# A change to a kernel

A Trainium2 kernel in raw Bass. Each change is traced through the code before it is run; then its result is given, and at the end why.

## The inputs

From the reference program:

~~~python
kernel_name = 'mk_sandwich_d1_jaxref_r4_64e541'
~~~

The reference program's inputs, by name, type and shape:

~~~text
L0_attn_x: float32 [2, 2048, 256]
L0_attn_Wq: float32 [256, 256]
L0_attn_Wk: float32 [256, 256]
L0_attn_Wv: float32 [256, 256]
L0_attn_Wo: float32 [256, 256]
L0_attn_q_norm_w: float32 [16]
L0_attn_k_norm_w: float32 [16]
L0_ffn_w1_w: float32 [1024, 256]
L0_ffn_w1_s: float32 [1024]
L0_ffn_w2_w: float32 [1024, 256]
L0_ffn_w2_s: float32 [1024]
L0_ffn_h1_w: float32 [1024, 1024]
L0_ffn_h1_s: float32 [1024]
L0_ffn_h2_w: float32 [1024, 1024]
L0_ffn_h2_s: float32 [1024]
L0_ffn_w3_w: float32 [256, 1024]
L0_ffn_w3_s: float32 [256]
~~~

## The kernel

This version passes the check below. Parts that the changes do not touch are left out, as marked.

~~~python
from contextlib import ExitStack
import numpy as np
import concourse.bass as bass
from concourse import mybir
F32 = mybir.dt.float32
F32R = mybir.dt.float32r
I32 = mybir.dt.int32
ALU = mybir.AluOpType
ACT = mybir.ActivationFunctionType
AX = mybir.AxisListType
P = 128
B, T, D = 2, 2048, 256
H, HD = 16, 16
HID = 1024
NT = B * T // P
# ... lines 16 to 18 left out
QH = 4
NU = B * H // QH
QW = 512
NQT = T // QW
# ... lines 23 to 26 left out
STRIP = 32
# ... lines 28 to 30 left out
TG = 4
NG = NT // TG
# ... lines 33 to 35 left out
W_ONE = NU - 1
# ... lines 37 to 41 left out
        self.nc, self.at = nc, start
# ... lines 43 to 46 left out
def at(it, per, n):
    return it * per + n
# ... lines 49 to 51 left out
def wait_apart(eng, passed, sem, value):
    eng.wait_ge(sem, value)
    eng.sem_inc(passed, 1)
class Chain:
    def __init__(self, eng, passed, sem, base=0):
        self.eng, self.passed, self.sem, self.base, self.n = eng, passed, sem, base, 0
# ... lines 58 to 67 left out
def peeled(eng, n, body):
    body(0, True, False)
    with eng.Fori(1, n - 1) as it:
        body(it, False, False)
    body(n - 1, False, True)
def score_banks():
    out = []
    for qt in reversed(range(NQT)):
# ... lines 76 to 89 left out
    for qt, banks in score_banks():
# ... lines 91 to 97 left out
def in_turn(banks):
    out = []
    for k in range(2):
        for n, (items, _) in enumerate(banks):
            out += [(n, item) for item in items[k:k + 1]]
    return out
GROUPS = score_groups()
# ... lines 105 to 109 left out
HAS_TRI = [any(tri for _, tri in banks) for _, banks, _ in GROUPS]
NMASK = sum(HAS_TRI)
FIRST = {}
for _i, (_qt, _banks, _) in enumerate(GROUPS):
    for _items, _ in _banks:
        FIRST.setdefault(_items[0][0] // KPQ, _i)
LAST = {qt: i for i, (qt, _, ends) in enumerate(GROUPS) if ends}
def build(nc, x, wq, wk, wv, wo, qw, kw, cos, sin, wffn, w1s, w2s, h1s, h2s, w3s, out):
# ... lines 118 to 123 left out
    with ExitStack() as top:
        g = Shared()
        g.passed = top.enter_context(nc.semaphore("passed"))
# ... lines 127 to 129 left out
        arena = Arena(nc, -(-nc.sbuf_base // 32) * 32)
        g.ident = arena("ident", [P, P])
        g.qk_small = arena("qk_small", [P, 1], I32)
        g.w_exact = arena("w_exact", [P, 1], I32)
        g.w_diff = arena("w_diff", [P, W_CHUNKS])
        g.ones = arena("ones", [P, 1])
        g.worst = arena("worst", [P, 1])
        weights_at = arena.at
        work_at = weights_at + W_CHUNKS * W_CHUNK * 4
        g.Wr = Arena(nc, weights_at)("Wr", [P, W_CHUNKS, W_CHUNK], F32R)
        g.Wf = Arena(nc, weights_at)("Wf", [P, W_CHUNKS, W_CHUNK])
# ... lines 141 to 143 left out
        g.V = work("V", [P, TPB, QH, STRIP])
        second_at = work.at + NU // B * TPB * QH * HD * 4
        g.vres = work("vres", [P, NU, TPB, QH * HD])
# ... lines 147 to 151 left out
        after = Arena(nc, weights_at + W_CHUNKS * W_CHUNK * 4)
# ... lines 153 to 160 left out
        g.mv = after("mv_ffn", [P, 3, TG, 2])
        g.sd = after("sd", [P, 3, TG])
        g.rs = after("rs", [P, 3, TG])
# ... lines 164 to 167 left out
def prep(nc, g, low, high, x, wq, wk, wv, qw, kw, cos, sin, qk_parts, v_second):
    ident, vres, passed = g.ident, g.vres, g.passed
    with ExitStack() as ctx:
        s_ = high
        def ps(name, shape):
            return ctx.enter_context(nc.psum_tensor(name, shape, F32))
        def sem(name):
            return ctx.enter_context(nc.semaphore(name))
# ... lines 176 to 185 left out
        mv = s_("mv", [P, NT // 2, 2])
# ... lines 187 to 214 left out
        pads_ready = sem("pads_ready")
# ... lines 216 to 218 left out
        rstd_ready = sem("rstd_ready")
        norm_ready = sem("norm_ready")
        var_ready = sem("var_ready")
        std_ready = sem("std_ready")
# ... lines 223 to 239 left out
        with nc.Block() as block:
            @block.sync
            def _(sp):
                for s in range(2):
                    sp.nop().then_inc(parts_out[s], 64)
# ... lines 245 to 255 left out
                def parts(it):
                    for s in range(2):
                        for part, (buf, ready) in enumerate(((hi, hi_ready), (lo, lo_ready))):
                            sp.wait_ge(ready, at(it, TG, 2 * s + 2))
                            for qk in range(2):
                                dst = qk_parts[part, qk, it // (NG // B)].rearrange("(c p) t -> p c t", p=P)[
                                    :, :, bass.ds((it % (NG // B)) * TG * P + 2 * s * P, 2 * P)]
                                sp.dma_start(dst, buf[:, s, 2 * qk:2 * qk + 2, :].bitcast(F32)).then_inc(
                                    parts_out[s], 16)
                with sp.Fori(0, NG // B) as it:
                    parts(it)
                for s in range(2):
                    sp.wait_ge(parts_out[s], (NG // B + 1) * 64)
                for i, piece in enumerate(reversed(range(NQT))):
                    load_pair_piece(sp, qk_parts, g.QT, g.KT, 0, piece, g.kq_in[piece])
                    it = NG // B + i
# ... lines 272 to 274 left out
                    sp.dma_start(v_second.rearrange("u p k e -> p u k e")[:, :, keys],
                                 vres[:, H // QH:NU, keys]).then_inc(v_out, 16)
            @block.gpsimd
            def _(pool):
                pool.memset(ident[:], 0.0).then_inc(ident_ready, 1)
                pool.memset(eps[:, 0:1], LN_EPS).then_inc(eps_ready, 1)
                pool.memset(eps[:, 1:2], RMS_EPS).then_inc(eps_ready, 1)
                pool.wait_ge(ident_ready, 1)
                pool.affine_select(out=ident[:], in_=ident[:], compare_op=ALU.not_equal, fill=1.0, base=0,
                                   pattern=[[-1, P]], channel_multiplier=1).then_inc(ident_ready, 1)
                pool.memset(g.V[:], 1.0).then_inc(pads_ready, 1)
                def body(it, first, last):
                    for j in range(TG):
                        s = j % 2
                        pool.wait_ge(rb_ready, at(it, TG, j + 1))
                        pool.tensor_tensor(rc[:, s, :], ra[:, s, :], rb[:, s, :], ALU.add).then_inc(rc_ready, 1)
                        pool.wait_ge(rc_ready, at(it, TG, j + 1))
                        pool.wait_ge(ri_ready, at(it, TG, j + 1))
                        wait(pool, tq_ready, at(it, TG, j - 1))
                        pool.tensor_tensor(rd[:, s, :].rearrange("p (g d) -> p g d", d=HD),
                                           rc[:, s, :].rearrange("p (g d) -> p g d", d=HD),
                                           ri[:, s, :].unsqueeze(2).to_broadcast([P, 2 * H, HD]),
                                           ALU.mult).then_inc(rd_ready, 1)
                peeled(pool, NG, body)
            @block.scalar
            def _(act):
                def half_std(half):
                    ts = slice(2 * half * TG, 2 * (half + 1) * TG)
                    act.wait_ge(var_ready, half + 1)
                    nc.scalar.activation(std[:, ts], mv[:, ts, 1], ACT.Sqrt, bias=eps[:, 0:1]).then_inc(std_ready, 1)
# ... lines 305 to 321 left out
                def body(it, first, last, stats_ahead):
                    for j in range(TG):
                        s = j % 2
                        if j == TG - 2 and not last:
                            act.wait_ge(norm_ready, it + 1 if first or stats_ahead else it)
                        if not (last and j >= TG - 2):
                            put_xn(*ahead(it, j + 2))
                        if not (last and j == TG - 1):
                            put_xnT(*ahead(it, j + 1))
                        act.wait_ge(qkv_ready, at(it, TG, j + 1))
                        wait(act, ms_ready, at(it, TG, j - 1))
                        nc.scalar.activation(sq[:, s, :], p_qk[s][:], ACT.Square).then_inc(sq_ready, 1)
                        nc.scalar.copy(
                            vres[:, bass.ds((it // (NG // B)) * (H // QH), H // QH),
                                 (it % (NG // B)) * TG + j, :],
                            p_v[s][:].rearrange("p (u e) -> p u e", e=QH * HD)).then_inc(v_ready, 1)
                        act.wait_ge(ms_ready, at(it, TG, j + 1))
                        wait(act, ri_ready, at(it, TG, j - 1))
                        nc.scalar.activation(rms[:, s, :], ms[:, s, :], ACT.Sqrt, bias=eps[:, 1:2],
                                             scale=1.0 / HD).then_inc(rms_ready, 1)
                        if stats_ahead and j == 2:
                            act.wait_ge(var_ready, it + 2)
                            nc.scalar.activation(g_std[:], g_mv[:, :, 1], ACT.Sqrt, bias=eps[:, 0:1]).then_inc(std_ready, 1)
                        if not (first and j < 2):
                            put_hi(*ahead(it, j - 2))
# ... lines 347 to 352 left out
                with act.Fori(1, NG - 3) as it:
                    body(it, False, False, True)
                with act.Fori(NG - 3, NG - 1) as it:
                    body(it, False, False, False)
                body(NG - 1, False, True, False)
                put_hi(NG - 1, TG - 2)
                put_hi(NG - 1, TG - 1)
            @block.vector
            def _(dve):
                step = Chain(dve, passed, dve_step)
                def half_stats(half):
# ... lines 364 to 368 left out
                    for t in range(ts.start, ts.stop):
                        step.add(nc.vector.bn_aggr(mv[:, t, :], stats[:, t, :]))
                    step.join()
                    dve.nop().then_inc(var_ready, 1)
                    dve.wait_ge(std_ready, half + 1)
                    step(nc.vector.reciprocal(rstd[:, ts], std[:, ts]))
                    nc.vector.scalar_tensor_tensor(out=nmr[:, ts], in0=mv[:, ts, 0], scalar=-1.0, in1=rstd[:, ts],
                                                   op0=ALU.mult, op1=ALU.mult).then_inc(norm_ready, 1)
                half_stats(0)
                dve.wait_ge(tab_in, 64)
                step(nc.vector.tensor_scalar(nw[:, 0, :], nw_raw[:, 0, :], HD ** -0.5, None, ALU.mult))
                step(nc.vector.tensor_copy(nw[:, 1, :], nw_raw[:, 1, :]))
                half = HD // 2
                for qk in range(2):
                    for a in range(2):
                        own = nw[:, qk, a * half:(a + 1) * half].unsqueeze(1).to_broadcast([P, TPB, half])
                        other = nw[:, qk, (1 - a) * half:(2 - a) * half].unsqueeze(1).to_broadcast([P, TPB, half])
                        dst = slice(a * half, (a + 1) * half)
                        step(nc.vector.tensor_tensor(T1[:, :, qk, dst], C[:], own, ALU.mult))
                        step(nc.vector.scalar_tensor_tensor(out=T2[:, :, qk, dst], in0=S[:],
                                                            scalar=1.0 if a else -1.0, in1=other,
                                                            op0=ALU.mult, op1=ALU.mult))
                half_stats(1)
                step(nc.vector.tensor_reduce(w_max[:], nw[:], AX.X, ALU.max, apply_absolute_value=True))
                step(nc.vector.tensor_tensor(w_prod[:], w_max[:, 0:1], w_max[:, 1:2], ALU.mult))
# ... lines 394 to 401 left out
                def group_stats(it, j):
# ... lines 403 to 405 left out
                    elif j == 2:
# ... lines 407 to 410 left out
                        dve.nop().then_inc(var_ready, 1)
                    else:
                        ts = bass.ds((it + 3) * TG, TG)
                        dve.wait_ge(std_ready, it + 2)
                        nc.vector.reciprocal(rstd[:, ts], g_std[:]).then_inc(rstd_ready, 1)
                        wait_apart(dve, passed, rstd_ready, it)
                        nc.vector.scalar_tensor_tensor(out=nmr[:, ts], in0=g_mv[:, :, 0], scalar=-1.0, in1=rstd[:, ts],
                                                       op0=ALU.mult, op1=ALU.mult).then_inc(norm_ready, 1)
                        wait_apart(dve, passed, norm_ready, it + 2)
                def body(it, first, last, stats_ahead):
                    for j in range(TG):
# ... lines 422 to 424 left out
                        pos = (it % (NG // B)) * TG + j
# ... lines 426 to 434 left out
                        nc.vector.tensor_tensor(ra4, qk4, T1[:, pos].unsqueeze(2).to_broadcast([P, 2, H, HD]),
                                                ALU.mult)
                        for a in range(2):
                            ins = nc.vector.tensor_tensor(
                                rb4[:, :, :, a * half:(a + 1) * half], qk4[:, :, :, (1 - a) * half:(2 - a) * half],
                                T2[:, pos, :, a * half:(a + 1) * half].unsqueeze(2).to_broadcast([P, 2, H, half]),
                                ALU.mult)
# ... lines 442 to 444 left out
                        nc.vector.reciprocal(ri[:, s, :], rms[:, s, :]).then_inc(ri_ready, 1)
                        if not (first and j < 2):
# ... lines 447 to 450 left out
                with dve.Fori(1, NG - 3) as it:
                    body(it, False, False, True)
                with dve.Fori(NG - 3, NG - 1) as it:
                    body(it, False, False, False)
                body(NG - 1, False, True, False)
                put_lo(NG - 1, TG - 2)
                put_lo(NG - 1, TG - 1)
            @block.tensor
            def _(pe):
# ... lines 460 to 474 left out
                def body(it, first, last):
                    for j in range(TG):
                        s = j % 2
                        if not (last and j == TG - 1):
                            turn_x(*ahead(it, j + 1))
                        pe.wait_ge(xnT_ready, at(it, TG, j + 1))
                        wait(pe, rb_ready, at(it, TG, j - 1))
                        for c in range(DC):
                            pe.matmul(p_qk[s][:], xnT[:, s, c, :], W[:, c, 0:2 * D], start=(c == 0),
                                      stop=(c == DC - 1))
                        wait(pe, v_ready, at(it, TG, j - 1))
                        for c in range(DC):
                            ins = pe.matmul(p_v[s][:], xnT[:, s, c, :], W[:, c, 2 * D:3 * D], start=(c == 0),
                                            stop=(c == DC - 1))
                        ins.then_inc(qkv_ready, 1)
                        if not (first and j < 2):
                            turn_qk(*ahead(it, j - 2))
                turn_x(0, 0)
                pe.wait_ge(w_in, 48)
                peeled(pe, NG, body)
                turn_qk(NG - 1, TG - 2)
                turn_qk(NG - 1, TG - 1)
def wait_prep_out(eng, g):
    for s in range(2):
        eng.wait_ge(g.parts_out[s], (NG + 1) * 64)
# ... lines 500 to 521 left out
def unbounded_attention(nc, g, s_, high, qk_parts, neg_max, attn_t):
    ident, passed, V, vres = g.ident, g.passed, g.V, g.vres
    with ExitStack() as ctx:
        def sem(name):
            return ctx.enter_context(nc.semaphore(name))
# ... lines 527 to 555 left out
        den_ready = sem("den_u")
        rden_ready = sem("rden_u")
# ... lines 558 to 564 left out
        cuts = [kb >= KPQ * qt for qt, kb, _, _ in items]
# ... lines 566 to 569 left out
        with nc.Block() as block:
            @block.sync
            def _(sp):
                with unbounded(sp):
                    wait_prep_out(sp, g)
                    sp.nop().then_inc(fin_out, QH * 16)
                    for piece in range(NQT):
                        load_quad_piece(sp, qk_parts, QS, KS, 0, piece, loaded)
                    with sp.Fori(0, NU) as u:
# ... lines 579 to 586 left out
                        for qt in range(NQT):
                            wait_apart(sp, passed, fin_ready, at(u, NQT, qt + 2))
                            for h in range(QH):
                                sp.dma_start(attn_t[0, b].rearrange("(q h d) t -> q h d t", h=QH, d=HD)[
                                    quad, h, :, qt * QW:(qt + 1) * QW],
                                    o_fin[h * STRIP:h * STRIP + HD, :]).then_inc(fin_out, 16)
                        wait_apart(sp, passed, used, at(u, NI, NI))
                        for piece in range(NQT):
                            load_quad_piece(sp, qk_parts, QS, KS, (u + 1) % NU, piece, loaded)
                    sp.wait_ge(fin_out, (NU * NQT + 1) * QH * 16)
                    sp.wait_ge(loaded, (NU + 1) * NLOAD)
            @block.gpsimd
            def _(pool):
                with unbounded(pool):
                    pool.memset(future_f[:], 0.0).then_inc(consts, 1)
                    pool.wait_ge(consts, 1)
                    pool.affine_select(out=future_f[:], in_=future_f[:], compare_op=ALU.is_ge, fill=MASKED, base=0,
                                       pattern=[[-1, P]], channel_multiplier=1).then_inc(consts, 1)
                    pool.wait_ge(consts, 2)
                    wait_prep_out(pool, g)
                    pool.memset(KS[PARTS:ROWS].bitcast(F32), 1.0).then_inc(ones_ready, 1)
                    with pool.Fori(0, NU) as u:
                        pool.wait_ge(rows_ready, at(u, NR, NR))
                        nc.gpsimd.tensor_copy(V[:, :, :, 0:HD], vres[:, bass.ds(u, 1)].rearrange(
                            "p o k (h d) -> p (o k) h d", d=HD)).then_inc(v_ready, 1)
                        n = 0
                        for i, cut in enumerate(cuts):
                            if cut:
                                n += 1
                                pool.wait_ge(prob_ready, at(u, NI, i + 1))
                                nc.gpsimd.affine_select(out=prob[:, 0:P], in_=prob[:, 0:P], compare_op=ALU.is_ge,
                                                        fill=0.0, base=0, pattern=[[1, P]],
                                                        channel_multiplier=-1).then_inc(cut_ready, 2)
                        pool.wait_ge(used, at(u, NI, NI))
            @block.scalar
            def _(act):
                with unbounded(act):
                    with act.Fori(0, NU) as u:
                        for i, (qt, kb, h, q0) in enumerate(items):
                            act.wait_ge(score_ready, at(u, NI, i + 1))
                            nc.scalar.activation(prob[:, 0:QW - q0], p_one[:, 0:QW - q0],
                                                 ACT.Exp).then_inc(prob_ready, 1)
            @block.tensor
            def _(pe):
                with unbounded(pe):
                    pe.wait_ge(consts_r, 2)
                    pe.wait_ge(ones_ready, 1)
                    with pe.Fori(0, NU) as u:
# ... lines 635 to 653 left out
                        for i, (qt, kb, h, q0) in enumerate(items):
# ... lines 655 to 664 left out
                            pe.matmul(p_out[h * STRIP:(h + 1) * STRIP, q0:QW], V[:, kb, h, :], prob[:, 0:w],
# ... lines 666 to 668 left out
            @block.vector
            def _(dve):
                with unbounded(dve):
# ... lines 672 to 674 left out
                    dve.nop().then_inc(mx_ready, 2)
                    dve.nop().then_inc(raw_ready, 1)
                    dve.nop().then_inc(fin_ready, 1)
                    with dve.Fori(0, NU) as u:
# ... lines 679 to 684 left out
                        nc.vector.tensor_scalar(neg[:], p_s[0][0:NR, 0:P], -1.0, None, ALU.mult).then_inc(neg_ready, 1)
                        dve.wait_ge(neg_out, at(u, 16, 16))
                        for qt in range(NQT):
# ... lines 688 to 691 left out
                            nc.vector.stream_shuffle(o_den[:], o_raw[:], [HD] * STRIP).then_inc(den_ready, 1)
                            wait_apart(dve, passed, den_ready, at(u, NQT, qt + 1))
                            nc.vector.reciprocal(o_den[:], o_den[:]).then_inc(rden_ready, 1)
                            wait_apart(dve, passed, rden_ready, at(u, NQT, qt + 1))
                            dve.wait_ge(fin_out, at(u, NQT * QH * 16, (qt + 1) * QH * 16))
                            nc.vector.tensor_tensor(o_fin[:], o_raw[:], o_den[:], ALU.mult).then_inc(fin_ready, 1)
def attention(nc, g, s_, x, wo, wffn, w1s, w2s, h1s, h2s, w3s, qk_parts, v_second, attn_t):
    QT, KT, V, vres, kq_in, staged, passed = g.QT, g.KT, g.V, g.vres, g.kq_in, g.staged, g.passed
    with ExitStack() as ctx:
# ... lines 701 to 707 stand in the diff
        p_o = [ctx.enter_context(nc.psum_tensor(f"p_o{i}", [P, QW], F32)) for i in range(2)]
        w_in = sem("w_staged")
# ... lines 710 to 719 left out
        den_ready = sem("den_ready")
        rden_ready = sem("rden_ready")
        o_ready = sem("o_ready")
        o_out = [sem(f"o_out{i}") for i in range(2)]
        NDMA = 16 * 16
        first = mix_first(nc, g, ctx, x, wo, w1s, w2s, h1s, h2s, w3s, attn_t,
                          [p_s[0][:, 0:QW], p_s[0][:, QW:2 * QW]], p_s[1][:, 0:1])
        with nc.Block() as block:
            @block.sync
            def _(sp):
                for s in range(2):
                    sp.nop().then_inc(o_out[s], 64)
                wait_prep_out(sp, g)
                def body(u, last, load_v=False, two=False):
                    b, quad = u // (H // QH), u % (H // QH)
                    if not last:
                        wait_apart(sp, passed, w_step, at(u, 3, 3))
                        if two:
                            wait_apart(sp, passed, w_two_step, at(u, 3, 3))
                        sp.dma_start(staged[:], wffn[u]).then_inc(w_in, 16)
                    for i, piece in enumerate(reversed(range(NQT))):
                        if not last:
                            wait_apart(sp, passed, scores_ready, at(u, NGR, LAST[piece] + 1))
                            load_pair_piece(sp, qk_parts, QT, KT, u + 1, piece, kq_in[piece])
# ... lines 744 to 750 stand in the diff
                                o_norm[i % 2][h * STRIP:h * STRIP + HD, :]).then_inc(o_out[i % 2], 16)
                    if load_v:
                        wait_apart(sp, passed, v_in, at(u, NQT, NQT))
                        sp.dma_start(vres[:, u], v_second[u]).then_inc(v_loaded, 16)
# ... lines 755 to 757 left out
                with sp.Fori(W_TWO, NU - 1) as u:
                    body(u, False)
                body(NU - 1, True)
                first.sync(sp)
                for s in range(2):
                    sp.wait_ge(o_out[s], (NU * NQT // 2 + 1) * 64)
            @block.gpsimd
            def _(pool):
# ... lines 766 to 771 left out
                def mask(buf, kinds):
                    b0 = 0
                    while b0 < len(kinds):
# ... lines 775 to 779 left out
                        elif tri:
                            v = buf[:, b0 * QW:m * QW].rearrange("p (a c) -> p a c", c=P)[
                                :, 0:tri[1] // P + 1:tri[1] // P, :]
                        if tri:
                            ins = nc.gpsimd.affine_select(out=v, in_=v, compare_op=ALU.is_ge, fill=0.0, base=0,
                                                          pattern=[[0, v.shape[1]], [1, P]],
# ... lines 786 to 791 stand in the diff
                        if HAS_TRI[i]:
                            n += 1
                            wait_apart(pool, passed, probs_ready, at(u, NGR, i + 1 + NSB))
                            mask(probs[i % NPB], [tuple(tri) for _, tri in banks]).then_inc(masked, 1)
                            if not HAS_TRI[(i + 1) % NGR] or GROUPS[(i + 1) % NGR][0] != qt:
                                if not first and qt == NQT - 1:
                                    wait_apart(pool, passed, probs_used, at(u, NGR, NPB))
                                    put_v(u, 0)
                                if not last and qt < NQT - 1:
                                    wait_apart(pool, passed, probs_used, at(u, NGR, LAST[qt + 1] + 1 + NPB))
# ... lines 802 to 813 stand in the diff
                act.nop().then_inc(probs_ready, NSB)
                with act.Fori(0, NU) as u:
                    for i, (qt, banks, ends) in enumerate(GROUPS):
                        n = len(banks) * QW
                        act.wait_ge(scores_ready, at(u, NGR, i + 1))
                        act.wait_ge(probs_used, at(u, NGR, i + 1))
                        nc.scalar.activation(probs[i % NPB][:, 0:n], p_s[i % NSB][:, 0:n],
                                             ACT.Exp).then_inc(probs_ready, 1)
                act.wait_ge(scores_ready, NU * NGR)
                for s in range(2):
                    act.wait_ge(o_out[s], (NU // B * NQT // 2 + 1) * 64)
                first.scalar(act)
            @block.tensor
            def _(pe):
                pe.nop().then_inc(probs_used, NPB)
                def scores(u, i):
                    qt, banks, _ = GROUPS[i]
# ... lines 831 to 841 left out
                def values(u, i):
# ... lines 843 to 846 left out
                    if qt == NQT - 1:
                        piece = min(kb for items, _ in banks for kb, *_ in items) // KPQ
# ... lines 849 to 852 left out
                    for n, (items, _) in enumerate(banks):
                        for kb, h, q0, w, c in items:
                            ins = pe.matmul(p_o[order % 2][h * STRIP:(h + 1) * STRIP, q0:q0 + w],
# ... lines 856 to 859 left out
                def body(u, first, last):
                    for i in range(0, NGR, 2):
                        for k in range(i, i + 2):
                            if k + NSB < NGR:
                                scores(u, k + NSB)
                            elif not last:
                                scores(u + 1, k + NSB - NGR)
                        for k in range(i, i + 2):
                            if k >= LAG:
                                values(u, k - LAG)
                            elif not first:
                                values(u - 1, NGR + k - LAG)
                for i in range(NSB):
                    scores(0, i)
                peeled(pe, NU, body)
                for i in range(LAG):
                    values(NU - 1, NGR - LAG + i)
                pe.wait_ge(probs_ready, NU * NGR + NSB)
                first.tensor(pe)
# ... lines 879 to 884 stand in the diff
                def round_weights(u, loaded, step, chunk):
                    wait_apart(dve, passed, loaded, at(u, 16, 16))
# ... lines 887 to 891 left out
                    nc.vector.tensor_reduce(g.w_diff[:, bass.ds(chunk, 1)], staged[:], AX.X, ALU.max,
                                            apply_absolute_value=True).then_inc(step, 1)
# ... lines 894 to 907 stand in the diff
                            round_weights(u, w_two_in, w_two_step, W_ONE + u)
                with dve.Fori(0, W_TWO) as u:
                    body(u, True, True)
                with dve.Fori(W_TWO, NU - 1) as u:
                    body(u, True, False)
                body(NU - 1, False, False)
                dve.wait_ge(w_step, 3 * W_ONE + 3)
                dve.wait_ge(w_two_step, 3 * W_TWO + 3)
                first.vector(dve)
def which_attention(eng, g):
    return eng.value_load(g.qk_small[0:1, 0:1], min_val=0, max_val=1)
def load_at(eng, g, attn_t, which, turn, landed):
    eng.dma_start(g.at_in[:], attn_t[bass.ds(which, 1), turn // (NG // B)].rearrange("o (c p) t -> (o p) c t", p=P)[
        :, :, bass.ds((turn % (NG // B)) * QW, QW)]).then_inc(landed, 16)
def load_x(eng, g, x, turn, landed):
    eng.dma_start(g.x_in[:], x.rearrange("(g t p) d -> g p t d", t=TG, p=P)[turn]).then_inc(landed, 16)
# ... lines 924 to 940 left out
def split_xf(nc, dve, g, b, bank, ready, before):
    hi, lo = by_token(g.xs[:, 0], b), by_token(g.xs[:, 1], b)
    nc.vector.tensor_copy(hi, bank_tokens(bank)).then_inc(ready, 1)
    dve.wait_ge(ready, before + 1)
    nc.vector.tensor_tensor(lo, bank_tokens(bank), hi.bitcast(F32), ALU.subtract).then_inc(ready, 1)
def ln_stats(nc, g, step, n, tile, var_ready):
# ... lines 947 to 949 left out
    for j in range(TG):
# ... lines 951 to 963 stand in the diff
        return ctx.enter_context(nc.semaphore(name))
# ... lines 965 to 971 left out
    summed = sem("summed")
# ... lines 973 to 979 stand in the diff
            sp.dma_start(g.S[:, i, :], w).then_inc(s_in, 16)
        sp.dma_start(g.S3[:], w3s.partition_broadcast(P)).then_inc(s_in, 16)
        sp.wait_ge(s_in, 5 * 16)
    def tensor(pe):
# ... lines 984 to 989 left out
        pe.wait_ge(step_m, MIX_STEPS)
# ... lines 991 to 1003 stand in the diff
            return banks[j // 2][:, (j % 2) * D:(j % 2 + 1) * D]
        def x2(j):
            return g.x2[:, 0, j]
# ... lines 1007 to 1013 stand in the diff
        step(nc.vector.tensor_tensor(g.x2[:, 0], g.x2[:, 0], g.x_in[:], ALU.add))
        assert step.n == MIX_X2
# ... lines 1016 to 1022 stand in the diff
            dve.wait_ge(xt_ready, b + 1)
# ... lines 1024 to 1027 left out
def ffn(nc, g, s_, wffn, x, attn_t, out):
    passed, S, S3, xfT, xs, x2 = g.passed, g.S, g.S3, g.xfT, g.xs, g.x2
    with ExitStack() as ctx:
        def sem(name):
            return ctx.enter_context(nc.semaphore(name))
# ... lines 1033 to 1043 left out
        USES = 2 * HC + HC + HC + TG
# ... lines 1045 to 1056 left out
        parts_ready = sem("parts_ready")
        y_ready = sem("y3_ready")
# ... lines 1059 to 1072 stand in the diff
            flat = Wx[:].rearrange("p q e -> p (q e)")
            cut, mats = 0, []
# ... lines 1075 to 1085 left out
        with nc.Block() as block:
            @block.sync
            def _(sp):
                sp.nop().then_inc(out_done, 16)
                which = which_attention(sp, g)
                load_at(sp, g, attn_t, which, 1, at_in)
                load_x(sp, g, x, 1, x_in)
                with sp.If(sp.value_load(g.w_exact[0:1, 0:1], min_val=0, max_val=1) == 0):
                    for i in range(W_CHUNKS):
                        sp.dma_start(g.Wf[:, i, :], wffn[i]).then_inc(w_in, 16)
                    sp.wait_ge(w_in, W_CHUNKS * 16)
                def store(turn):
                    sp.dma_start(ov[turn], ob[:]).then_inc(out_done, 16)
                def body(it, first, last):
                    if not last:
                        wait_apart(sp, passed, y_made, at(it, TG, TG))
                        load_at(sp, g, attn_t, which, (it + 2) % NG, at_in)
                    if not first:
                        wait_apart(sp, passed, ob_ready, it)
                        store(it - 1)
                    if not last:
                        wait_apart(sp, passed, step_m, at(it, MIX_STEPS, MIX_X2))
                        load_x(sp, g, x, (it + 2) % NG, x_in)
                peeled(sp, NG, body)
                sp.wait_ge(ob_ready, NG)
                store(NG - 1)
                sp.wait_ge(out_done, (NG + 1) * 16)
                sp.wait_ge(at_in, NG * 16)
                sp.wait_ge(x_in, NG * 16)
            @block.tensor
            def _(pe):
                def wait_read(it, n):
                    turn, n = (0, n) if n >= 0 else (-1, n + USES)
                    if n >= 4 * HC:
                        pe.wait_ge(y_ready, at(it, TG, TG + TG * turn + n - 4 * HC + 1))
                    elif n >= 2 * HC:
                        pe.wait_ge(h23_ready, at(it, 2 * HC, 2 * HC + 2 * HC * turn + n - 2 * HC + 1))
                    elif n % 2:
# ... lines 1124 to 1126 left out
                def program(exact):
# ... lines 1128 to 1131 left out
                    def body(it, first, last):
# ... lines 1133 to 1158 left out
                        if not last:
                            pe.wait_ge(at_in, at(it, 16, 16))
                            project(pe, g, p_mix, y_made)
                        for layer, (W, src_s, src) in enumerate(((H1, ha_s, ha), (H2, hb_s, hb))):
                            if layer == 1 and not last:
                                wait_apart(pe, passed, step_m, at(it, MIX_STEPS, MIX_STEPS))
# ... lines 1165 to 1184 left out
                    peeled(pe, NG, body)
                by_weights(pe, program)
# ... lines 1187 to 1195 stand in the diff
                            n = 2 * m
                            act.wait_ge(pe_ready, at(it, USES, n + 1))
# ... lines 1198 to 1209 stand in the diff
                                k = (layer - 1) * HC + m
                                act.wait_ge(pe_ready, at(it, USES, n + 1))
                                if exact:
                                    act.wait_ge(parts_ready, at(it, NPARTS, 2 * k + 2))
                                dst = temp[k % N_TEMP][:] if exact else whole_out[:, m, :]
# ... lines 1215 to 1222 stand in the diff
                dve.nop().then_inc(y_ready, TG)
                dve.nop().then_inc(parts_ready, 2 * N_TEMP)
# ... lines 1225 to 1230 left out
                def y_tile(j):
                    return y[:, j]
# ... lines 1233 to 1239 stand in the diff
                    dve.wait_ge(out_done, at(turn, 16, 16))
                    nc.vector.tensor_tensor(ob[:], y[:], x2[:, turn % 2], ALU.add).then_inc(ob_ready, 1)
                    wait_apart(dve, passed, ob_ready, turn + 1)
                def tail_start(turn):
                    step = Chain(dve, passed, step_f, at(turn, LN_STEPS, 0))
                    wait_apart(dve, passed, y_ready, at(turn, TG, 2 * TG))
                    ln_stats(nc, g, step, 2, y_tile, var_f)
                    return step
                def program(exact):
                    if exact:
                        dve.nop().then_inc(xs_ready, 2 * DC)
# ... lines 1251 to 1253 left out
                    def body(it, first, last):
                        for m in range(HC):
# ... lines 1256 to 1261 left out
                            nc.vector.scalar_tensor_tensor(out=dst, in0=bank[n % NBK][:], scalar=S[:, 1, m:m + 1],
                                                           in1=gate[m % 2][:], op0=ALU.mult,
                                                           op1=ALU.mult).then_inc(h1_ready, 1)
# ... lines 1265 to 1267 left out
                        if not first:
                            step_t = tail_start(it - 1)
                        if not last:
                            slot = (it + 1) % 2
                            step = Chain(dve, passed, step_m, at(it, MIX_STEPS, 0))
                            wait_apart(dve, passed, y_made, at(it, TG, TG))
                            ln_stats(nc, g, step, 0, mix_y, var_m)
# ... lines 1275 to 1288 stand in the diff
                            if exact:
                                for m in range(HC):
                                    dve.wait_ge(h23_ready, at(it, 2 * HC, 2 * HC + (layer - 2) * HC + m + 1))
                                    split(it, (layer - 1) * HC + m, dst, m)
                            if layer == 2 and not last:
# ... lines 1294 to 1300 left out
                        for j in range(TG):
                            n = 4 * HC + j
                            dve.wait_ge(pe_ready, at(it, USES, n + 1))
                            nc.vector.tensor_tensor(y[:, j], bank[n % NBK][:, 0:D], S3[:], ALU.mult).then_inc(y_ready, 1)
                    peeled(dve, NG, body)
                    tail_end(NG - 1, tail_start(NG - 1))
# ... lines 1307 to 1337 left out
~~~

## The check

Each version is built for the chip and then run in the instruction-level simulator with its race detector on. The run must end, and the outputs must be finite and agree with the reference within bounds. A version can fail by a data race, a semaphore race, a deadlock, NaN or inf, wrong values, a read of memory that it has not written, or a refusal by the build. The simulator fills memory that was never written with NaN and refuses most reads of bytes that still belong to an earlier tile.

## Change 1, to the kernel above

~~~diff
--- before.py
+++ after.py
@@ -701,7 +701,7 @@
         def sem(name):
             return ctx.enter_context(nc.semaphore(name))
         o_sb = [s_(f"o_sb{i}", [P, QW]) for i in range(2)]
-        den = s_("den", [P, QW])
+        den = [s_(f"den{i}", [P, QW]) for i in range(2)]
         o_norm = [s_(f"o_norm{i}", [P, QW]) for i in range(2)]
         probs = [s_(f"probs{i}", [P, 2 * QW]) for i in range(NPB)]
         p_s = [ctx.enter_context(nc.psum_tensor(f"p_sc{i}", [P, 2 * QW], F32)) for i in range(NSB)]
@@ -744,7 +744,7 @@
                         if two and i == 1:
                             wait_apart(sp, passed, w_step, at(u, 3, 6))
                             sp.dma_start(staged[:], wffn[W_ONE + u]).then_inc(w_two_in, 16)
-                        wait_apart(sp, passed, o_ready, at(u, NQT, i + 1))
+                        wait_apart(sp, passed, o_ready, at(u, NQT, i + 3))
                         for h in range(QH):
                             sp.dma_start(attn_t[1, b].rearrange("(q h d) t -> q h d t", h=QH, d=HD)[
                                 quad, h, :, piece * QW:(piece + 1) * QW],
@@ -786,6 +786,10 @@
                                                           channel_multiplier=-1)
                         b0 = m
                     return ins
+                def divide(u, i):
+                    wait_apart(pool, passed, den_ready, at(u, NQT, i + 1))
+                    wait_apart(pool, passed, o_out[i % 2], at(u, 128, 64 * (i // 2) + 64))
+                    pool.tensor_tensor(o_norm[i % 2][:], o_sb[i % 2][:], den[i % 2][:], ALU.divide).then_inc(o_ready, 1)
                 def body(u, first, last, second):
                     n = 0
                     for i, (qt, banks, ends) in enumerate(GROUPS):
@@ -802,12 +806,17 @@
                                     if second:
                                         pool.wait_ge(v_loaded, at(u, 16, 32 - (H // QH) * 16))
                                     put_v(u + 1, qt + 1)
+                                if qt < NQT - 1:
+                                    divide(u, NQT - 2 - qt)
+                                elif not first:
+                                    divide(u - 1, NQT - 1)
                 body(0, True, False, False)
                 with pool.Fori(1, H // QH - 1) as u:
                     body(u, False, False, False)
                 with pool.Fori(H // QH - 1, NU - 1) as u:
                     body(u, False, False, True)
                 body(NU - 1, False, True, False)
+                divide(NU - 1, NQT - 1)
                 first.gpsimd(pool)
             @block.scalar
             def _(act):
@@ -879,6 +888,7 @@
             @block.vector
             def _(dve):
                 dve.nop().then_inc(o_copied, 2)
+                dve.nop().then_inc(o_ready, 2)
                 dve.wait_ge(g.v_out, NQT * 16)
                 dve.nop().then_inc(w_step, 3)
                 dve.nop().then_inc(w_two_step, 3)
@@ -894,14 +904,10 @@
                 def body(u, one, two):
                     for i, qt in enumerate(reversed(range(NQT))):
                         dve.wait_ge(probs_used, at(u, NGR, LAST[qt] + 1 + NPB))
+                        dve.wait_ge(o_ready, at(u, NQT, i + 1))
                         nc.vector.tensor_copy(o_sb[i % 2][:], p_o[i % 2][:]).then_inc(o_copied, 1)
                         wait_apart(dve, passed, o_copied, at(u, NQT, i + 1 + 2))
-                        nc.vector.stream_shuffle(den[:], o_sb[i % 2][:], [HD] * STRIP).then_inc(den_ready, 1)
-                        dve.wait_ge(den_ready, at(u, NQT, i + 1))
-                        nc.vector.reciprocal(den[:], den[:]).then_inc(rden_ready, 1)
-                        dve.wait_ge(rden_ready, at(u, NQT, i + 1))
-                        dve.wait_ge(o_out[i % 2], at(u, 128, 64 * (i // 2) + 64))
-                        nc.vector.tensor_tensor(o_norm[i % 2][:], o_sb[i % 2][:], den[:], ALU.mult).then_inc(o_ready, 1)
+                        nc.vector.stream_shuffle(den[i % 2][:], o_sb[i % 2][:], [HD] * STRIP).then_inc(den_ready, 1)
                         if i == 0 and one:
                             round_weights(u, w_in, w_step, u)
                         if i == 1 and two:
@@ -951,13 +957,14 @@
         step.add(nc.vector.bn_aggr(g.mv[:, n, j], g.st[:, n, j]))
     step.join()
     nc.vector.tensor_scalar(g.mv[:, n, :, 1], g.mv[:, n, :, 1], LN_EPS, None, ALU.add).then_inc(var_ready, 1)
+def ln_rstd(pool, g, n, ready):
+    pool.tensor_scalar(g.rs[:, n], g.mv[:, n, :, 1], -0.5, None, ALU.pow).then_inc(ready, 1)
 def ln_apply(nc, g, step, n, tile, out):
-    step(nc.vector.reciprocal(g.rs[:, n], g.sd[:, n]))
     for j in range(TG):
         step.add(nc.vector.tensor_scalar(out(j), tile(j), g.mv[:, n, j, 0:1], g.rs[:, n, j:j + 1],
                                          ALU.subtract, ALU.mult))
-MIX_STEPS = 2 * TG + 1 + TG + 1 + 2 * TG + 1 + TG
-MIX_X2 = 2 * TG + 1 + TG + 1
+MIX_STEPS = 2 * TG + TG + 1 + 2 * TG + TG
+MIX_X2 = 2 * TG + TG + 1
 def mix_first(nc, g, ctx, x, wo, w1s, w2s, h1s, h2s, w3s, attn_t, banks, p_flag):
     passed, ones, worst = g.passed, g.ones, g.worst
     def sem(name):
@@ -973,7 +980,7 @@
     y_made = sem("y_made_m")
     step_m = sem("step_m")
     var_ready = sem("var_m")
-    std_ready = sem("std_m")
+    rstd_ready = sem("rstd_m")
     xt_ready = sem("xt_m")
     def sync(sp):
         for i, w in enumerate((w1s, w2s, h1s, h2s)):
@@ -991,13 +998,13 @@
         turn_xf(pe, g, banks, xt_ready)
     def gpsimd(pool):
         pool.memset(ones[:], 1.0).then_inc(ones_ready, 1)
+        for n in range(2):
+            pool.wait_ge(var_ready, n + 1)
+            ln_rstd(pool, g, n, rstd_ready)
     def scalar(act):
         load_at(act, g, attn_t, which_attention(act, g), 0, at_in)
         act.dma_start(g.Wo[:], wo.rearrange("(c p) n -> p c n", p=P)).then_inc(wo_in, 16)
         load_x(act, g, x, 0, x_in)
-        for n in range(2):
-            act.wait_ge(var_ready, n + 1)
-            nc.scalar.activation(g.sd[:, n], g.mv[:, n, :, 1], ACT.Sqrt).then_inc(std_ready, 1)
     def vector(dve):
         step = Chain(dve, passed, step_m)
         def y(j):
@@ -1007,7 +1014,7 @@
         nc.vector.tensor_reduce(worst[:], g.w_diff[:], AX.X, ALU.max).then_inc(worst_ready, 1)
         dve.wait_ge(y_made, TG)
         ln_stats(nc, g, step, 0, y, var_ready)
-        dve.wait_ge(std_ready, 1)
+        dve.wait_ge(rstd_ready, 1)
         ln_apply(nc, g, step, 0, y, x2)
         dve.wait_ge(x_in, 16)
         step.join()
@@ -1016,7 +1023,7 @@
         ln_stats(nc, g, step, 1, x2, var_ready)
         dve.wait_ge(summed, 1)
         nc.vector.tensor_scalar(g.w_exact[0:1, :], p_flag[0:1, 0:1], 0.0, None, ALU.is_le)
-        dve.wait_ge(std_ready, 2)
+        dve.wait_ge(rstd_ready, 2)
         ln_apply(nc, g, step, 1, x2, lambda j: g.xf[:, j])
         assert step.n == MIX_STEPS
         for b in range(2):
@@ -1059,14 +1066,14 @@
         step_f = sem("step_f")
         step_m = sem("step_mf")
         var_f = sem("var_f")
-        std_f = sem("std_f")
+        rstd_f = sem("rstd_f")
         var_m = sem("var_mf")
-        std_m = sem("std_mf")
+        rstd_m = sem("rstd_mf")
         y_made = sem("y_made_f")
         xt_ready = sem("xt_f")
         ob_ready = sem("ob_ready")
         out_done = sem("out_done")
-        LN_STEPS = 2 * TG + 1 + TG
+        LN_STEPS = 2 * TG + TG
         NPARTS = 2 * CHUNKS
         ov = out.rearrange("(g t p) d -> g p t d", t=TG, p=P)
         def weights(Wx):
@@ -1187,9 +1194,6 @@
             @block.scalar
             def _(act):
                 act.nop().then_inc(h23_ready, 2 * HC)
-                def tail(turn):
-                    act.wait_ge(var_f, turn + 1)
-                    nc.scalar.activation(g.sd[:, 2], g.mv[:, 2, :, 1], ACT.Sqrt).then_inc(std_f, 1)
                 def program(exact):
                     def body(it, first, last):
                         for m in range(HC):
@@ -1198,12 +1202,6 @@
                             act.wait_ge(h1_ready, at(it, HC, m + 1))
                             nc.scalar.activation(gate[m % 2][:], bank[n % NBK][:], ACT.Silu,
                                                  scale=S[:, 0, m:m + 1]).then_inc(gate_ready, 1)
-                        if not first:
-                            tail(it - 1)
-                        if not last:
-                            for k in range(2):
-                                act.wait_ge(var_m, at(it, 2, k + 1))
-                                nc.scalar.activation(g.sd[:, k], g.mv[:, k, :, 1], ACT.Sqrt).then_inc(std_m, 1)
                         for layer, whole_out in ((2, hb), (3, ha)):
                             for m in range(HC):
                                 n = layer * HC + m
@@ -1215,8 +1213,20 @@
                                 nc.scalar.activation(dst, bank[n % NBK][:], ACT.Gelu,
                                                      scale=S[:, layer, m:m + 1]).then_inc(h23_ready, 1)
                     peeled(act, NG, body)
-                    tail(NG - 1)
                 by_weights(act, program)
+            @block.gpsimd
+            def _(pool):
+                def body(it, first, last):
+                    if not first:
+                        wait_apart(pool, passed, var_f, it)
+                        ln_rstd(pool, g, 2, rstd_f)
+                    if not last:
+                        for k in range(2):
+                            wait_apart(pool, passed, var_m, at(it, 2, k + 1))
+                            ln_rstd(pool, g, k, rstd_m)
+                peeled(pool, NG, body)
+                pool.wait_ge(var_f, NG)
+                ln_rstd(pool, g, 2, rstd_f)
             @block.vector
             def _(dve):
                 dve.nop().then_inc(h1_ready, 2)
@@ -1233,7 +1243,7 @@
                 def mix_y(j):
                     return p_mix[j // 2][:, (j % 2) * D:(j % 2 + 1) * D]
                 def tail_end(turn, step):
-                    dve.wait_ge(std_f, turn + 1)
+                    dve.wait_ge(rstd_f, turn + 1)
                     ln_apply(nc, g, step, 2, y_tile, y_tile)
                     step.join()
                     assert step.n == LN_STEPS
@@ -1275,14 +1285,14 @@
                         if not first:
                             tail_end(it - 1, step_t)
                         if not last:
-                            dve.wait_ge(std_m, at(it, 2, 1))
+                            dve.wait_ge(rstd_m, at(it, 2, 1))
                             ln_apply(nc, g, step, 0, mix_y, lambda j: x2[:, slot, j])
                             step.join()
                             dve.wait_ge(x_in, at(it, 16, 16))
                             step(nc.vector.tensor_tensor(x2[:, slot], x2[:, slot], g.x_in[:], ALU.add))
                             assert step.n == MIX_X2
                             ln_stats(nc, g, step, 1, lambda j: x2[:, slot, j], var_m)
-                            dve.wait_ge(std_m, at(it, 2, 2))
+                            dve.wait_ge(rstd_m, at(it, 2, 2))
                             ln_apply(nc, g, step, 1, lambda j: x2[:, slot, j], lambda j: g.xf[:, j])
                             assert step.n == MIX_STEPS
                         for layer, dst in ((2, hb_s), (3, ha_s)):
~~~

### Trace

1. Inventory, in diff order.
   - `den` becomes two buffers.
   - SP's `o_ready` wait moves from `i + 1` to `i + 3`.
   - Pool gains `divide` (reads `o_sb`, `den`; writes `o_norm`) and its placement in `body`, with one call after the last body.
   - DVE primes `o_ready` by 2, gains an `o_ready` wait, and loses the reciprocal, the multiply and the `o_out` wait.
   - `ln_rstd` on Pool writes `g.rs` by `pow`; `ln_apply` loses its reciprocal step; the step constants shrink.
   - In `mix_first`, ACT's Sqrt goes and Pool gets two `ln_rstd`.
   - In `ffn`, ACT's Sqrt calls go, a Pool program appears, and DVE waits on `rstd_f` and `rstd_m`.

2. `o_ready` count. Number the outputs k = 4u + i. DVE's nop gives 2 and each divide gives 1. SP waits for k + 3, which is the priming plus divides 0..k. For k = 0 it is 3, for k = 31 it is 34, and the final total is 2 + 32 = 34. DVE waits for k + 1 before the copy: k = 0 and 1 pass on priming, k = 2 needs 3, which is divide 0 done. Could Pool's increment stand in for the nop's? Divide 0 waits on `den_ready`, incremented by DVE after that nop, so the two are ordered.

3. Attention buffers. Copy k overwrites `o_sb[k%2]` and shuffle k overwrites `den[k%2]`. The last reader of both is divide k-2, and the new `dve.wait_ge(o_ready, at(u, NQT, i + 1))` covers both. Divide k reads them after `den_ready` k + 1, and the shuffle itself followed `o_copied`. For `o_norm`, `at(u, 128, 64 * (i // 2) + 64)` gives 64 at k = 0 and 1, 128 at k = 2, and 192 at k = 4, so the store of k-2 has landed. That store waited on divide k-2, which also closes write after write.

4. Placement of divides. For qt = 2, 1, 0 the index `NQT - 2 - qt` is 0, 1, 2. At qt = 3 of the next unit it is `divide(u - 1, 3)`, and the final call supplies `divide(7, 3)`. The order is 0, 1, 2, 3 per unit and 32 calls in all, provided the guard fires once per qt. From unit 1 on, the same guard drives the four `put_v` calls per unit, whose count SP waits on as `at(u, NQT, NQT)`. The group list itself is left out.

5. Can Pool block PE's masks in a cycle? `divide(u, 0)` follows all masks of qt = 2 and needs values through `LAST[3]`. The neighbouring `put_v(u + 1, 3)` already waits for `LAST[3] + 1 + NPB`, so PE reaches that point without later masks. What is new is DVE's shuffle after it. DVE before `den(u, 1)` runs `round_weights(u)`, needing `w_in` from SP at the top of body(u). SP reaches that after `o_ready` of (u-1, 3), which is the divide at qt = 3 of unit u, earlier on Pool's queue than `divide(u, 1)`. That holds.

6. The late divide is the tightest point. SP in body(u) at i = 3 waits for `divide(u, 3)`, which Pool issues only after masking qt = 3 of unit u + 1. Those masks need scores of u + 1, hence `kq_in` of pieces 3 and 2. SP loads pieces 3, 2, 1, 0 before the respective `o_ready` wait, so piece 0 is issued before the i = 3 wait. The stored `o_out` that `divide(u, 3)` needs is (u, 1), earlier on SP. DVE's copy (u+1, 0) needs `divide(u, 2)`, already issued in body(u). Copy (u+1, 1) needs `divide(u, 3)`, which does not need that copy. With `two`, SP at i = 1 waits for `w_step` 3u + 6, supplied by DVE right after shuffle (u, 0); DVE's `w_two_in` then follows SP's DMA, issued before SP's wait on divide 1. No cycle.

7. `v_loaded`. SP's vres load in body(u) now comes after the late divide, in unit u + 1. Pool at u = 3 asks for 48 - 32 = 16, the load of body(0). At u = 6 it asks for 64, the load of body(3). `divide(3, 3)` was issued in Pool's body(4). That is enough slack.

8. Removed DVE waits. `o_out` guarded only `o_norm`, which DVE no longer writes. After the loops DVE enters `first.vector` possibly before `divide(7, 3)` has read `o_sb`. Would mix buffers lie over `o_sb` or `den`? The `s_` base is left out. `o_norm`, allocated next to them, was already read by the last stores without DVE waiting for those, so neighbours in this arena are not evidently reused. Growth is 2048 bytes; the total cannot be formed.

9. Operands. The divide is fp32 in SBUF, and `ln_rstd` reads and writes fp32 SBUF; neither touches PSUM, which the Trainium skill's page on PSUM forbids to GpSimd. Whether `divide` and `pow` are accepted there the Trainium skill does not say. `den` holds row 16 of each 32-row strip, a sum of exponentials through V's ones, so it is positive. The pow input is variance plus `LN_EPS`, so also positive.

10. Step counts, with TG = 4. Before: 8+1+4+1+8+1+4 = 27; now 8+4+1+8+4 = 25, with two reciprocals gone. `MIX_X2` is 13, `LN_STEPS` is 12. The SP and PE waits use the names and follow.

11. `g.rs` now has a writer on Pool. The first trip: `ln_stats` raises the variance semaphore on the in-place eps add, Pool writes `rs[:, k]`, and DVE waits `rstd_m` 1 or 2. Next trip: may Pool overwrite `rs[:, 1]` while DVE's last `ln_apply` reads it? `ln_stats` performs `step.join()` on cumulative `step_m` before its variance increment, so those reads are complete. `rs[:, 2]` is closed by the join in `tail_end`. `g.mv` is rewritten only after DVE has seen the corresponding rstd increment.

12. FFN Pool order. Trip 0 takes `var_m` 1, 2. Trip it takes `var_f` it, then `var_m` 2it+1, 2it+2, matching DVE: `tail_start`, mix stats, `tail_end`, second stats. The last trip takes only `var_f` 7, then `wait_ge(var_f, NG)` takes 8. DVE's `rstd_f` waits are 1..8. Both weight programs raise the same counts. ACT's removed blocks only wrote `sd`; its remaining activations keep `pe_ready`, and in exact mode `parts_ready`.

13. `mix_first`: Pool sets `ones` before waiting on `var_ready`, so the flag matmul has its input and `summed` can arrive. The `ln_rstd` calls give 1 and 2, as DVE waits.

14. Weighing. No printed line yields a failure. The riskiest new access is Pool's delayed read of `o_sb` and `den`, closed by DVE's `o_ready` wait; the late `divide(u - 1, 3)` is closed against deadlock by the piece loads before SP's wait. Residual risk lies in the hidden arena layout and in the builder's acceptance of the two operations. The forecast is a pass.

Verdict before the run: it passes the check (chance of passing: 77 in 100).

### Result

The version was refused by the build.

~~~text
AssertionError: tensor_tensor on nc.gpsimd: divide with in0 dt.float32, in1 dt.float32 and out dt.float32 has no Pool-engine datapath: with a floating-point out the Pool engine runs only pow, or add, subtract and mult on floating-point inputs (neuron-cc: NCC_IBIR766 "the Pool engine only supports pow/add/subtract/mult for float TensorTensor", or NCC_IXCG966 / NCC_IXCG083 when in0 is a 32- or 64-bit integer); use nc.vector.tensor_tensor
  line 764, in attention: @block.gpsimd
  line 813, in _: body(0, True, False, False)
  line 810, in body: divide(u, NQT - 2 - qt)
  line 792, in divide: pool.tensor_tensor(o_norm[i % 2][:], o_sb[i % 2][:], den[i % 2][:], ALU.divide).then_inc(o_ready, 1)
~~~

## Trying a fix

The build stops at the first `divide(u, NQT - 2 - qt)` in `body(0, True, False, False)`. Line 792 asks `nc.gpsimd` for `ALU.divide` with float32 `o_sb`, `den` and `o_norm`. The message lists what Pool runs with a floating-point out: `pow`, and `add`, `subtract` and `mult` on floating-point inputs. The change set this off by folding DVE's reciprocal and multiply into one Pool divide; step 9 only left its acceptance open. A repair has to form the same quotient on Pool from listed operations: `den` to the power -1.0, in place, then a multiply. The multiply reads what the power wrote, so a completed count must stand between them. `rden_ready` is still declared and lost its only use. Moving the reciprocal back to DVE would undo part of the offload. The other Pool arithmetic printed is `add`, `mult` and `ln_rstd`'s `pow`, so no second divide needs mending.

~~~diff
--- before.py
+++ after.py
@@ -789,6 +789,8 @@
                 def divide(u, i):
                     wait_apart(pool, passed, den_ready, at(u, NQT, i + 1))
+                    pool.tensor_scalar(den[i % 2][:], den[i % 2][:], -1.0, None, ALU.pow).then_inc(rden_ready, 1)
+                    wait_apart(pool, passed, rden_ready, at(u, NQT, i + 1))
                     wait_apart(pool, passed, o_out[i % 2], at(u, 128, 64 * (i // 2) + 64))
-                    pool.tensor_tensor(o_norm[i % 2][:], o_sb[i % 2][:], den[i % 2][:], ALU.divide).then_inc(o_ready, 1)
+                    pool.tensor_tensor(o_norm[i % 2][:], o_sb[i % 2][:], den[i % 2][:], ALU.mult).then_inc(o_ready, 1)
                 def body(u, first, last, second):
                     n = 0
~~~

Both operations are on the message's list. Call k = 4u + i raises `rden_ready` to k + 1, the value awaited, up to 32. Shuffle k + 2 rewrites that `den` only after `o_ready` counts multiply k, which follows the power. No buffer is added. The risks are the builder's view of `pow` with a scalar, which `ln_rstd` shares, and faults hidden by the early refusal: the arena total and what the mix buffers cover. A pass is likelier than not. Chance of passing: 74 in 100.

The patched version was refused by the build.

~~~text
AssertionError: tensor_scalar on nc.gpsimd: op0=pow and op1=bypass must each be one of bypass, add, subtract, mult, max, min, is_equal, is_gt, is_ge, is_le, is_lt, the Pool engine's TENSOR_SCALAR op set (neuron-cc: NCC_IXCG966 "Instruction engine check failed (Pool)"; a bit-vector op pair is a Vector-engine-only form there, NCC_IBIR766). not_equal and the bit-vector ops run on nc.vector.tensor_scalar; divide, pow, mod and abs_max on neither engine's tensor_scalar
  line 764, in attention: @block.gpsimd
  line 815, in _: body(0, True, False, False)
  line 812, in body: divide(u, NQT - 2 - qt)
  line 791, in divide: pool.tensor_scalar(den[i % 2][:], den[i % 2][:], -1.0, None, ALU.pow).then_inc(rden_ready, 1)
~~~

### A second try, on top of the first

The first try's patch fell short: `ALU.divide` is gone, but `tensor_scalar` does not take `ALU.pow`. The new message says `pow` is outside Pool's TENSOR_SCALAR set and runs on neither engine's `tensor_scalar`; it stops at `divide`, line 791. The first message granted `pow` to Pool's float `tensor_tensor` only, a limit that the first cause overlooked. `ln_rstd` holds the same slip with -0.5 and would be refused next. A repair has to supply both exponents as fp32 tensors and keep the powers on Pool. A two-column tile beside `g.ones` lies in front of `weights_at`, so the attention, mix and ffn buffers do not cover it. Pool fills it once in `attention`, counting 2 on `rden_ready`; `divide`, call k = 4u + i, then waits for k + 3 instead of k + 1. Each column is broadcast over the operand's row.

~~~diff
--- before.py
+++ after.py
@@ -134,4 +134,5 @@
         g.w_diff = arena("w_diff", [P, W_CHUNKS])
         g.ones = arena("ones", [P, 1])
+        g.powers = arena("powers", [P, 2])
         g.worst = arena("worst", [P, 1])
         weights_at = arena.at
@@ -787,8 +788,12 @@
                         b0 = m
                     return ins
+                pool.memset(g.powers[:, 0:1], -1.0).then_inc(rden_ready, 1)
+                pool.memset(g.powers[:, 1:2], -0.5).then_inc(rden_ready, 1)
+                wait_apart(pool, passed, rden_ready, 2)
                 def divide(u, i):
                     wait_apart(pool, passed, den_ready, at(u, NQT, i + 1))
-                    pool.tensor_scalar(den[i % 2][:], den[i % 2][:], -1.0, None, ALU.pow).then_inc(rden_ready, 1)
-                    wait_apart(pool, passed, rden_ready, at(u, NQT, i + 1))
+                    pool.tensor_tensor(den[i % 2][:], den[i % 2][:], g.powers[:, 0:1].to_broadcast([P, QW]),
+                                       ALU.pow).then_inc(rden_ready, 1)
+                    wait_apart(pool, passed, rden_ready, at(u, NQT, i + 3))
                     wait_apart(pool, passed, o_out[i % 2], at(u, 128, 64 * (i // 2) + 64))
                     pool.tensor_tensor(o_norm[i % 2][:], o_sb[i % 2][:], den[i % 2][:], ALU.mult).then_inc(o_ready, 1)
@@ -961,5 +966,6 @@
     nc.vector.tensor_scalar(g.mv[:, n, :, 1], g.mv[:, n, :, 1], LN_EPS, None, ALU.add).then_inc(var_ready, 1)
 def ln_rstd(pool, g, n, ready):
-    pool.tensor_scalar(g.rs[:, n], g.mv[:, n, :, 1], -0.5, None, ALU.pow).then_inc(ready, 1)
+    pool.tensor_tensor(g.rs[:, n], g.mv[:, n, :, 1], g.powers[:, 1:2].to_broadcast([P, TG]),
+                       ALU.pow).then_inc(ready, 1)
 def ln_apply(nc, g, step, n, tile, out):
     for j in range(TG):
~~~

Every power is now a float `tensor_tensor`, the form the first message lists for Pool. `rden_ready` ends at 2 + 32 = 34, and its first wait orders both memsets before all later Pool reads, those of ffn included. The tile adds 8 bytes per partition, perhaps padded, in front of the left-out layout. That layout, the mix buffers' placement over `o_sb` or `den`, and faults later in the build remain the risks; a pass is moderately likely. Chance of passing: 72 in 100.

The patched version passed the check.

The run confirms that the build takes `pow` in both `tensor_tensor` forms and that values and counts hold; the patched version was not run on a chip. The patch cures the fault for the check. The wait between power and multiply orders a real read after write. Nothing of the change is given up, and no printed place is left to mend. That no buffer covers `g.powers` rests partly on the left-out `Arena`. The first forecast's "Both operations are on the message's list" is false for the scalar form of `pow`: that list was for `tensor_tensor`.

## Why change 1 failed

The rule comes from the two messages and belongs to an instruction form on an engine, not to an operation alone: a float power is legal on Pool with a tensor exponent and illegal with a scalar one. Before the change these lines were safe because the softmax reciprocal ran on DVE and the square roots of the normalisations on ACT, each followed by a DVE reciprocal. Semaphore values play no part in either refusal. The scalar power in `ln_rstd` was a second fault of the same kind in the change, which the build had not yet reached.

On a chip. The build refuses this version, so no program exists and nothing reaches a chip.

The trace in hindsight. Step 9 stopped short. It left the acceptance of `divide` and `pow` open: it checked memory space and dtype but not the operation against the engine and the instruction form. Step 14 turned that open question into residual risk under a pass. Its sentence "No printed line yields a failure" is false: the `ALU.divide` in `divide` is printed and is what the build refused, and the scalar `ALU.pow` in `ln_rstd` is printed too. Its forecast of a pass was wrong. The printed code gave a warning: every Pool `tensor_tensor` printed in the passing kernel uses `ALU.add` or `ALU.mult`, while the reciprocals stand on `nc.vector`. The change was the first in the printed code to put a float division or a power on Pool, so this place deserved the weight, ahead of the deadlock analysis.

Step 14 also named the delayed read of `o_sb` and `den` as the riskiest access; the riskiest new item was the operation code. The patched version keeps the `o_ready` scheme of steps 2 and 3 and the placement of step 4, and it passes.

The first try repeated the slip one level down: it read a list given for `tensor_tensor` as if it held for `tensor_scalar`.

To carry over. When a change moves arithmetic from the Vector or Scalar engine to Pool, check each operation code against the exact instruction form before tracing any semaphore. By these messages a float `tensor_tensor` on Pool takes pow, add, subtract and mult but not divide, and `tensor_scalar` takes neither pow nor divide, on Pool or on the Vector engine.
